# A change to a kernel

A Trainium2 kernel in raw Bass. Each change is traced through the code before it is run; then its result is given, and at the end why.

## The inputs

From the reference program:

~~~python
kernel_name = 'mk_xattn_ffn_d2_seqx_r8_c8d6c7'
~~~

The reference program's inputs, by name, type and shape:

~~~text
x: float32 [8, 256, 128]
ctx_1024: float32 [8, 64, 128]
mask_Bx1x1xS2_ik0: int32 [8, 1, 1, 64]
mask_1x1xSxS2_ik0: int32 [1, 1, 256, 64]
L0_xattn_Wq: float32 [128, 128]
L0_xattn_Wk: float32 [128, 128]
L0_xattn_Wv: float32 [128, 128]
L0_xattn_Wp: float32 [128, 128]
L0_xattn_bp: float32 [128]
L0_ffn_Wg: float32 [128, 16]
L0_ffn_bg: float32 [16]
L0_ffn_bias: float32 [16]
L0_ffn_W1: float32 [16, 128, 256]
L0_ffn_b1: float32 [16, 256]
L0_ffn_W2: float32 [16, 256, 128]
L0_ffn_b2: float32 [16, 128]
L1_xattn_Wq: float32 [128, 128]
L1_xattn_bq: float32 [128]
L1_xattn_Wk: float32 [128, 128]
L1_xattn_bk: float32 [128]
L1_xattn_Wv: float32 [128, 128]
L1_xattn_bv: float32 [128]
L1_ffn_Wg: float32 [128, 8]
L1_ffn_W1: float32 [8, 128, 512]
L1_ffn_b1: float32 [8, 512]
L1_ffn_W2: float32 [8, 512, 128]
L1_ffn_b2: float32 [8, 128]
~~~

## The kernel

This version passes the check below. Parts that the changes do not touch are left out, as marked.

~~~python
from contextlib import ExitStack
import concourse.bass as bass
from concourse import mybir
ALU = mybir.AluOpType
ACT = mybir.ActivationFunctionType
AX = mybir.AxisListType
F32 = mybir.dt.float32
BF16 = mybir.dt.bfloat16
I32 = mybir.dt.int32
U32 = mybir.dt.uint32
P = 128
B, S, D = 8, 256, 128
S2 = 64
H, DH = 16, 8
TOK = B * S
NT = TOK // P
QT = S // P
NC = H // 2
SCALE = DH ** -0.5
EPS = 1e-5
Q_PART = [0, 0, 0, 1, 1, 2]
K_PART = [0, 1, 2, 0, 1, 0]
NP = len(Q_PART)
KR = NP * 2 * DH
# ... lines 25 to 29 left out
U = 8
# ... lines 31 to 34 left out
ROW = D + 1
# ... lines 36 to 38 left out
def tensors(nc, ctx):
    m = Named()
    def sb(name, shape, dt=F32):
        return ctx.enter_context(nc.sbuf_tensor(name, shape, dt))
    m.ident = sb("ident", [P, P])
    m.identb = sb("identb", [P, P], BF16)
# ... lines 45 to 47 left out
    m.sel = sb("sel", [80, NC, P], BF16)
    m.hmask = sb("hmask", [KR, 2])
# ... lines 50 to 55 left out
    m.vb = [sb(f"vb{L}", [P, B, NC, 32]) for L in (0, 1)]
    m.kst = sb("kst", [KR, B, NC, 2, S2], BF16)
    m.wp = sb("wp", [P, P])
# ... lines 59 to 67 left out
    m.w2_0 = sb("w2_0", [P, 2, E0N * D])
    m.b1_0 = sb("b1_0", [P, E0N, 2])
    m.b2_0 = sb("b2_0", [P, E0N * D])
    m.b1_1 = sb("b1_1", [P, E1N, 4])
    m.x = sb("x", [P, NT, D])
# ... lines 73 to 77 left out
    m.krep = sb("krep", [KR, NC, B, S2], BF16)
# ... lines 79 to 82 left out
    m.subT = sb("subT", [S2, S])
    m.live = sb("live", [P, B, S], BF16)
    m.mb = sb("mb", [S2, B, S], BF16)
# ... lines 86 to 93 left out
    m.xn = sb("xn", [P, 2, QT, D])
    m.xnT = sb("xnT", [P, 2, S])
    m.qf = sb("qf", [P, 2, S])
    m.qr = sb("qr", [P, 2, S])
# ... lines 98 to 104 stand in the diff
    m.oT = sb("oT", [P, 2, 2, S])
    m.rec = sb("rec", [P, 2, 2 * NC, 2])
    m.att = sb("att", [P, 2, 2 * NC, 2, DH])
    m.attT = sb("attT", [P, 2, S])
    m.xl = sb("xl", [P, 2, 2, QT, ROW])
    m.xlT = sb("xlT", [P, 2, S])
# ... lines 111 to 139 left out
    m.xbT = sb("xbT", [P, 2, S])
    m.hb = sb("hb", [P, 2, F0])
    m.hT = sb("hT", [P, 2, 4 * S])
    m.yb = sb("yb", [P, 8, D])
    m.w1b = sb("w1b", [P, 2, F0])
    m.place = sb("place", [P, NB0], I32)
    m.ps = [ctx.enter_context(nc.psum_tensor(f"ps{i}", [P, 512], F32)) for i in range(8)]
    m.w1_1 = m.w1_0[:, :].rearrange("p (e f) -> p e f", e=E1N)
    m.w2_1 = m.w2_0[:, :, :].rearrange("p g (e d) -> p (g e d)", e=E0N).rearrange("p (e g d) -> p e g d", e=E1N, g=4)
    m.b2_1 = m.b2_0[:, 0:E1N * D]
# ... lines 150 to 159 left out
def mixture_kernel(nc, a, out):
    with ExitStack() as ctx:
# ... lines 162 to 164 left out
        ys = [nc.dram_tensor(f"ys{L}", [2 * TOK, D], F32).ap() for L in (0, 1)]
        PA, PT_, PO, PM, PJ, PG = m.ps[0:2], m.ps[2:4], m.ps[4], m.ps[5], m.ps[6], m.ps[7]
        sem = Named()
        sem.in_q = ctx.enter_context(nc.semaphore("in_q"))
        sem.in_l1 = ctx.enter_context(nc.semaphore("in_l1"))
        sem.in_small = ctx.enter_context(nc.semaphore("in_small"))
        sem.zero_ok = ctx.enter_context(nc.semaphore("zero_ok"))
        sem.vb_ok = ctx.enter_context(nc.semaphore("vb_ok"))
        sem.sub_ok = ctx.enter_context(nc.semaphore("sub_ok"))
        sem.xp_ok = ctx.enter_context(nc.semaphore("xp_ok"))
        sem.mb_ok = ctx.enter_context(nc.semaphore("mb_ok"))
        sem.v0_ok = ctx.enter_context(nc.semaphore("v0_ok"))
        sem.mb0_ok = ctx.enter_context(nc.semaphore("mb0_ok"))
        sem.in_const = ctx.enter_context(nc.semaphore("in_const"))
        sem.in_ctx = ctx.enter_context(nc.semaphore("in_ctx"))
        sem.in_mask = ctx.enter_context(nc.semaphore("in_mask"))
        sem.in_ffn = ctx.enter_context(nc.semaphore("in_ffn"))
        sem.in_w1 = ctx.enter_context(nc.semaphore("in_w1"))
        sem.filled = ctx.enter_context(nc.semaphore("filled"))
        sem.v_step = ctx.enter_context(nc.semaphore("v_step"))
        sem.a_step = ctx.enter_context(nc.semaphore("a_step"))
        sem.g_step = ctx.enter_context(nc.semaphore("g_step"))
        sem.ctx_ps = ctx.enter_context(nc.semaphore("ctx_ps"))
        sem.ctx_ok = ctx.enter_context(nc.semaphore("ctx_ok"))
        sem.k_ps = ctx.enter_context(nc.semaphore("k_ps"))
        sem.k_split = ctx.enter_context(nc.semaphore("k_split"))
        sem.krep_in = ctx.enter_context(nc.semaphore("krep_in"))
        sem.kst_ok = ctx.enter_context(nc.semaphore("kst_ok"))
        sem.v_ps = ctx.enter_context(nc.semaphore("v_ps"))
        sem.v_ok = ctx.enter_context(nc.semaphore("v_ok"))
        sem.sub_ps = ctx.enter_context(nc.semaphore("sub_ps"))
        sem.keep_ok = ctx.enter_context(nc.semaphore("keep_ok"))
        sem.live_ps = ctx.enter_context(nc.semaphore("live_ps"))
        sem.live_ok = ctx.enter_context(nc.semaphore("live_ok"))
        sem.var1 = ctx.enter_context(nc.semaphore("var1"))
        sem.guess1 = ctx.enter_context(nc.semaphore("guess1"))
        sem.xn_ok = ctx.enter_context(nc.semaphore("xn_ok"))
        sem.xn_ps = ctx.enter_context(nc.semaphore("xn_ps"))
        sem.xnT_ok = ctx.enter_context(nc.semaphore("xnT_ok"))
        sem.q_ps = ctx.enter_context(nc.semaphore("q_ps"))
        sem.qf_ok = ctx.enter_context(nc.semaphore("qf_ok"))
        sem.qh_ok = ctx.enter_context(nc.semaphore("qh_ok"))
        sem.qr_ok = ctx.enter_context(nc.semaphore("qr_ok"))
        sem.qm_ok = ctx.enter_context(nc.semaphore("qm_ok"))
        sem.ql_ok = ctx.enter_context(nc.semaphore("ql_ok"))
        sem.a_ps = ctx.enter_context(nc.semaphore("a_ps"))
        sem.mx_ok = ctx.enter_context(nc.semaphore("mx_ok"))
        sem.mx_ps = ctx.enter_context(nc.semaphore("mx_ps"))
        sem.rm_ok = ctx.enter_context(nc.semaphore("rm_ok"))
        sem.t_ps = ctx.enter_context(nc.semaphore("t_ps"))
        sem.pT_ok = ctx.enter_context(nc.semaphore("pT_ok"))
        sem.o_ps = ctx.enter_context(nc.semaphore("o_ps"))
        sem.oT_ok = ctx.enter_context(nc.semaphore("oT_ok"))
        sem.on_ps = ctx.enter_context(nc.semaphore("on_ps"))
        sem.att_ok = ctx.enter_context(nc.semaphore("att_ok"))
        sem.at_ps = ctx.enter_context(nc.semaphore("at_ps"))
        sem.attT_ok = ctx.enter_context(nc.semaphore("attT_ok"))
        sem.pj_ps = ctx.enter_context(nc.semaphore("pj_ps"))
        sem.x1_ok = ctx.enter_context(nc.semaphore("x1_ok"))
        sem.var2 = ctx.enter_context(nc.semaphore("var2"))
        sem.guess2 = ctx.enter_context(nc.semaphore("guess2"))
        sem.xl_ok = ctx.enter_context(nc.semaphore("xl_ok"))
        sem.xl2_ok = ctx.enter_context(nc.semaphore("xl2_ok"))
        sem.xl_ps = ctx.enter_context(nc.semaphore("xl_ps"))
        sem.xlT_ok = ctx.enter_context(nc.semaphore("xlT_ok"))
        sem.lg_ps = ctx.enter_context(nc.semaphore("lg_ps"))
        sem.lg_ok = ctx.enter_context(nc.semaphore("lg_ok"))
        sem.oh_ok = ctx.enter_context(nc.semaphore("oh_ok"))
        sem.rank_ps = ctx.enter_context(nc.semaphore("rank_ps"))
        sem.slot_ok = ctx.enter_context(nc.semaphore("slot_ok"))
        sem.cnt_ps = ctx.enter_context(nc.semaphore("cnt_ps"))
        sem.gate_d = ctx.enter_context(nc.semaphore("gate_d"))
        sem.gate_e = ctx.enter_context(nc.semaphore("gate_e"))
        sem.gate_ok = ctx.enter_context(nc.semaphore("gate_ok"))
        sem.table_ok = ctx.enter_context(nc.semaphore("table_ok"))
        sem.pad_ok = ctx.enter_context(nc.semaphore("pad_ok"))
        sem.padded = ctx.enter_context(nc.semaphore("padded"))
        sem.mbc_ok = ctx.enter_context(nc.semaphore("mbc_ok"))
        sem.bx_ps = ctx.enter_context(nc.semaphore("bx_ps"))
        sem.bxT_ok = ctx.enter_context(nc.semaphore("bxT_ok"))
        sem.place_ok = ctx.enter_context(nc.semaphore("place_ok"))
        sem.bh_ps = ctx.enter_context(nc.semaphore("bh_ps"))
        sem.bw_ok = ctx.enter_context(nc.semaphore("bw_ok"))
        sem.bh_ok = ctx.enter_context(nc.semaphore("bh_ok"))
        sem.by_ps = ctx.enter_context(nc.semaphore("by_ps"))
        sem.by_ok = ctx.enter_context(nc.semaphore("by_ok"))
        sem.ex_ps = ctx.enter_context(nc.semaphore("ex_ps"))
        sem.exT_ok = ctx.enter_context(nc.semaphore("exT_ok"))
        sem.eh_ps = ctx.enter_context(nc.semaphore("eh_ps"))
        sem.ehT_ok = ctx.enter_context(nc.semaphore("ehT_ok"))
        sem.ey_ps = ctx.enter_context(nc.semaphore("ey_ps"))
        sem.ey_ok = ctx.enter_context(nc.semaphore("ey_ok"))
        sem.eb_in = ctx.enter_context(nc.semaphore("eb_in"))
        sem.xo_ok = ctx.enter_context(nc.semaphore("xo_ok"))
        sem.stored = ctx.enter_context(nc.semaphore("stored"))
# ... lines 260 to 266 stand in the diff
        EN = [E0N, E1N]
        block = ctx.enter_context(nc.Block())
        def wait(eng, which, value):
            if not isinstance(value, int) or value > 0:
                eng.wait_ge(which, value)
        def eight(engine, table, j, top):
# ... lines 273 to 279 stand in the diff
                        stage(L, i + lead, *more)
        def store(sp, b):
            sp.wait_ge(sem.xo_ok, b + 1)
            sp.dma_start(out.rearrange("b s d -> (b s) d")[b * S:(b + 1) * S, :].rearrange("(t p) d -> p t d", p=P),
                         m.x[:, 2 * b:2 * b + 2, :]).then_inc(sem.stored, 16)
        @block.sync
        def _(sp):
            for dst, src in ((m.ident[:], a["c_ident"]),
                             (m.ctxr[:], a["ctx_1024"].rearrange("b k d -> (b k) d").rearrange("(t p) d -> p t d", p=P)),
                             (wk[0][:], a["L0_xattn_Wk"]), (wv[0][:], a["L0_xattn_Wv"])):
                sp.dma_start(dst, src).then_inc(sem.in_ctx, 16)
            def load_x(g):
                sp.dma_start(m.x[:, 4 * g:4 * g + 4, :], a["x"].rearrange("b s d -> (b s) d")[2 * g * S:2 * (g + 1) * S, :]
# ... lines 293 to 295 left out
            def ffn_weights(L, b):
                E, EE = slice(2 * b, 2 * b + 2), 2 * b
                for dst, src in ((m.w1_0[:, EE * F0:(EE + 2) * F0].rearrange("p (e f) -> p e f", e=2), a["L0_ffn_W1"][E].rearrange("e d f -> d e f")),
                                 (m.w2_0[:, 0, EE * D:(EE + 2) * D].rearrange("p (e d) -> p e d", e=2), a["L0_ffn_W2"][E, 0:P, :].rearrange("e f d -> f e d")),
                                 (m.w2_0[:, 1, EE * D:(EE + 2) * D].rearrange("p (e d) -> p e d", e=2), a["L0_ffn_W2"][E, P:2 * P, :].rearrange("e f d -> f e d")),
                                 (m.b2_0[:, EE * D:(EE + 2) * D], a["L0_ffn_b2"][E].rearrange("e d -> (e d)").partition_broadcast(P))):
                    sp.dma_start(dst, src).then_inc(sem.in_ffn, 16)
            def fill(L, b):
                if b == 0:
                    sp.wait_ge(sem.in_const, 16 * 8)
                    sp.wait_ge(sem.zero_ok, 1)
                    sp.dma_start(xs0[PAD0:PAD0 + P, :], m.padrow[:, 0:ROW]).then_inc(sem.filled, 16)
                sp.dma_start(xs1[b * REG1 + CAP:b * REG1 + 2 * CAP, :].rearrange("(p r) d -> p (r d)", r=2),
                             m.padrow[:]).then_inc(sem.filled, 16)
                if b % 2:
                    i = b // 2
                    sp.dma_start(ys[1][i * 1024:(i + 1) * 1024, :].rearrange("(p r) d -> p (r d)", r=8),
                                 m.zero).then_inc(sem.filled, 16)
            def k_rows(L):
                for i, part in enumerate(K_PART):
                    sp.wait_ge(sem.k_split, 3 * L + part + 1)
                    if i == 0 and L == 1:
                        sp.wait_ge(sem.kst_ok, 1)
                    sp.dma_start(m.krep[16 * i:16 * i + 16, :, :, :].rearrange("r c b k -> r c (b k)"),
                                 [m.kh, m.km, m.kl][part][:, :]).then_inc(sem.krep_in, 16)
            k_rows(0)
            load_x(1)
# ... lines 323 to 333 stand in the diff
                    for done in back[L]:
                        sp.wait_ge(done, 16 * (NB0 if L == 0 else 2 * E1N) // len(back[L]))
                if n >= 2:
                    sp.wait_ge(sem.mbc_ok, n - 1)
                for k in range(2):
# ... lines 339 to 351 stand in the diff
                sp.dma_start(xs0[bass.ds(r, P), :], m.padrow[:, 0:ROW]).then_inc(sem.padded, 16)
            sp.wait_ge(sem.table_ok, 1)
            for done in sent[0]:
                sp.wait_ge(done, 16 * NT)
            sp.wait_ge(sem.padded, 16 * E0N)
            sp.wait_ge(sem.filled, 16 * (1 + E1N + 4))
            def load_block(j, u, wait):
# ... lines 359 to 361 left out
                if wait is not None:
                    sp.wait_ge(sem.place_ok, wait)
                sp.dma_start(m.xb[:, u, :], xs0[bass.ds(r, P), :]).then_inc(xb_in[u], 16)
            row = []
# ... lines 366 to 383 stand in the diff
            for e in range(E1N):
                if e >= 4:
                    sp.wait_ge(back[1][e % 4], 32 * (e // 4))
                r = sp.value_load(m.blk_r[0:1, e:e + 1], min_val=0, max_val=E1N * REG1 - CAP)
                for h in range(2):
                    sp.dma_start(m.xb[:, 2 * (e % 4) + h, :], xs1[bass.ds(r + h * P, P), :]).then_inc(xb_in[e % 4], 16)
            for b in range(B):
                back_rows(1, b)
# ... lines 392 to 396 left out
        def _(pe):
            mm = pe.matmul
            pe.wait_ge(sem.in_ctx, 16 * 4)
            for t in range(4):
                i = pe.transpose(PA[0][:, t * P:(t + 1) * P], m.ctxr[:, t, :], m.ident[:])
            i.then_inc(sem.ctx_ps, 1)
            pe.wait_ge(sem.ctx_ok, 1)
            mm(PA[1][:, :], wk[0][:], m.ctxT[:]).then_inc(sem.k_ps, 1)
            for L in (0, 1):
                if L == 1:
                    pe.wait_ge(sem.in_l1, 16 * 6)
                for g in range(2):
                    if L == 1:
                        pe.wait_ge(sem.v_ok, g + 1)
                    for b in range(4):
                        i = mm(PT_[g][:, b * P:(b + 1) * P], m.ctxD[:, 4 * g + b, :], wv[L][:])
                    i.then_inc(sem.v_ps, 1)
            pe.wait_ge(sem.keep_ok, 1)
            for t in range(2):
                i = pe.transpose(PG[0:S2, t * P:(t + 1) * P], m.mf[:, t, :], m.ident[:])
            i.then_inc(sem.sub_ps, 1)
            def masks_and_keys():
                pe.wait_ge(sem.k_split, 1)
                pe.wait_ge(sem.keep_ok, 2)
                pe.wait_ge(sem.qr_ok, 1)
                for g in range(4):
                    mm([PA[0], PA[1], PO, PJ][g][:], m.onesb[0:S2, :], m.keep[:, 2 * g:2 * g + 2, :]).then_inc(sem.live_ps, 1)
                pe.wait_ge(sem.v_ok, 4)
# ... lines 425 to 439 stand in the diff
            def q_product(L, b):
                n = B * L + b
# ... lines 442 to 457 stand in the diff
                if L == 1:
# ... lines 459 to 474 stand in the diff
                if u == 0:
                    pe.wait_ge(sem.rm_ok, n + 1)
                if 4 * n + u >= 2:
                    pe.wait_ge(sem.pT_ok, 4 * n + u - 1)
# ... lines 479 to 485 stand in the diff
                n = B * L + b
                if n == 0 or n == B:
                    pe.wait_ge(sem.v_ok, 2 * L + 2)
# ... lines 489 to 491 left out
                for c in range(NC):
                    r = 32 * (c % 4)
                    i = mm(PO[r:r + 32, (c // 4) * S:(c // 4 + 1) * S], vb[L][:, b, c, :], m.pT[:, c, :])
                i.then_inc(sem.o_ps, 1)
            def o_transpose(L, b):
                n = B * L + b
                pe.wait_ge(sem.oT_ok, n + 1)
                for t in range(QT):
                    for g in range(2):
                        i = pe.transpose(PO[:, (2 * t + g) * P:(2 * t + g + 1) * P], m.oT[:, n % 2, g, t * P:(t + 1) * P], m.ident[:])
# ... lines 502 to 533 stand in the diff
                i.then_inc(sem.lg_ps, 1)
# ... lines 535 to 540 stand in the diff
                mm(o[0], m.onesb[:], m.s2[:, (b + 2) % 3, :, 0:EN[L]], start=False, stop=True, skip_group_check=True)
                mm(o[1], m.upper[:], oh[1], start=False, stop=False, skip_group_check=True)
                mm(o[1], m.onesb[:], m.s1[:, n % 2, :, 0:EN[L]], start=False, stop=True, skip_group_check=True).then_inc(sem.rank_ps, 1)
            def counts(L):
# ... lines 545 to 563 stand in the diff
                    wait(pe, sem.bxT_ok, s - 1)
                    pe.wait_ge(xb_in[u], (s - u) * (16 // U) + 16)
                    pe.transpose(m.ps[u % 2][:, 0:P], m.xb[:, u, 0:D], m.ident[:]).then_inc(sem.bx_ps, 1)
                if first <= 1 <= last:
                    pe.wait_ge(sem.bxT_ok, s)
                    pe.wait_ge(sem.bw_ok, s)
                    wait(pe, sem.bh_ok, s - 2)
# ... lines 571 to 574 left out
                if first <= 2 <= last:
# ... lines 576 to 579 left out
                    wait(pe, sem.by_ok, s - 3)
                    for g in range(2):
                        i = pe.matmul(m.ps[6 + (u - 2) % 2][:, 0:D], m.hT[:, (u - 2) % 2, g * P:(g + 1) * P],
                                      m.w2_0[:, g, bass.ds(e * D, D)], start=(g == 0), stop=(g == 1))
# ... lines 584 to 587 left out
            for s in range(NB0 + 2):
                block_step(s, s % U, first=max(0, s - NB0 + 1), last=s)
            pe.wait_ge(sem.by_ok, NB0)
            steps(1, order(1))
            counts(1)
            def expert_x(e):
                pe.wait_ge(xb_in[e % 4], 16 * (NB0 // U) + 32 * (e // 4 + 1))
                if e >= 1:
                    pe.wait_ge(sem.exT_ok, e)
                for t in range(2):
                    i = pe.transpose(PM[:, t * P:(t + 1) * P], m.xb[:, 2 * (e % 4) + t, 0:D], m.ident[:])
                i.then_inc(sem.ex_ps, 1)
            def expert_h(e):
                pe.wait_ge(sem.exT_ok, e + 1)
                for g in range(4):
                    if 4 * e + g >= 4:
                        pe.wait_ge(sem.ehT_ok, 4 * e + g - 3)
                    mm(m.ps[g][:, 0:S], m.w1_1[:, e, g * P:(g + 1) * P], m.xbT[:, e % 2, :]).then_inc(sem.eh_ps, 1)
            def expert_y(e):
                if e >= 2:
                    pe.wait_ge(sem.ey_ok, e - 1)
                o = [PJ, PG][e % 2]
                pe.wait_ge(sem.ehT_ok, 4 * e + 4)
                for t in range(2):
                    for g in range(4):
                        i = mm(o[:, t * P:(t + 1) * P], m.hT[:, e % 2, g * S + t * P:g * S + (t + 1) * P], m.w2_1[:, e, g, :],
# ... lines 614 to 626 left out
        def _(dve):
# ... lines 628 to 632 left out
            tt, ts, stt, copy = dve.tensor_tensor, dve.tensor_scalar, dve.scalar_tensor_tensor, dve.tensor_copy
# ... lines 634 to 641 left out
            def keys(L):
                dve.wait_ge(sem.krep_in, 16 * NP * (L + 1))
                if L == 1:
                    dve.wait_ge(sem.t_ps, 4 * B)
# ... lines 646 to 648 left out
            def split_keys(L):
                if L == 1:
                    dve.wait_ge(sem.in_l1, 16 * 6)
                    dve.wait_ge(sem.krep_in, 16 * NP)
                dve.wait_ge(sem.k_ps, L + 1)
                then(ts(m.kf[:], [PA[1], PT_[0]][L][:], m.bk[:, 0:1] if L else 0.0, None, ALU.add))
                copy(m.kh[:], m.kf[:]).then_inc(sem.k_split, 1)
                dve.wait_ge(sem.k_split, 3 * L + 1)
                then(tt(m.kr[:], m.kf[:], m.kh[:], ALU.subtract))
                copy(m.km[:], m.kr[:]).then_inc(sem.k_split, 1)
                dve.wait_ge(sem.k_split, 3 * L + 2)
                tt(m.kl[:], m.kr[:], m.km[:], ALU.subtract).then_inc(sem.k_split, 1)
            def split_values(L):
                if L == 1:
                    dve.wait_ge(sem.in_l1, 16 * 6)
                for g in range(2):
                    dve.wait_ge(sem.v_ps, 2 * L + g + 1)
                    for h in range(2):
                        rows = slice(64 * h, 64 * h + 64)
                        src = PT_[g][rows, :].rearrange("p (b c h d) -> p b c h d", b=4, c=NC, h=2)[:, :, :, h, :]
# ... lines 669 to 675 left out
            def constants_and_live():
                dve.wait_ge(sem.in_const, 16 * 8)
                copy(m.identb[:], m.ident[:])
                copy(m.upper[:], m.upperf[:])
                for g in range(4):
                    dve.wait_ge(sem.live_ps, g + 1)
                    ts(m.live[:, 2 * g:2 * g + 2, :], [PA[0], PA[1], PO, PJ][g][:].rearrange("p (b q) -> p b q", b=2), 1.0, None,
# ... lines 683 to 690 left out
            copy(m.sel[:].rearrange("p c k -> p (c k)"), m.self32[:])
            split_values(1)
            def statistics(v, n, b, ready):
# ... lines 694 to 700 left out
                ts(ve[:, n % 2, :], mv[:, n % 2, :, 1], EPS, None, ALU.add).then_inc(ready, 1)
            def root(v, n, guess):
# ... lines 703 to 707 left out
                then(stt(r, tv, 1.5, g, ALU.add, ALU.mult))
            def combine(L, b):
                n = B * L + b
                dve.wait_ge(yl_in[n % 2], 32 * (n // 2 + 1))
                for k in range(2):
                    for t in range(QT):
                        x = m.x[:, 2 * b + t, :]
                        i = stt(x, m.yl[:, n % 2, k, t, :], m.wt[:, k, 2 * b + t:2 * b + t + 1], x, ALU.mult, ALU.add)
# ... lines 716 to 719 left out
            def statistics1(L, b):
# ... lines 721 to 727 left out
            def normal1(L, b):
                n = B * L + b
                root(0, n, sem.guess1)
                wait(dve, sem.xn_ps, n - 1)
# ... lines 732 to 735 left out
            def q_biased(L, b):
                n = B * L + b
                dve.wait_ge(sem.q_ps, n + 1)
                stt(m.qf[:, n % 2, :], PJ[:, 0:S], m.bq[:, 0:1], m.live[:, b, :], ALU.add, ALU.mult).then_inc(sem.qf_ok, 1)
            def q_rest(L, b):
                n = B * L + b
                dve.wait_ge(sem.qh_ok, n + 1)
                src = m.qf[:, n % 2, :] if L else PJ[:, 0:S]
                tt(m.qr[:, n % 2, :], src, m.qh[:, n % 2, :], ALU.subtract).then_inc(sem.qr_ok, 1)
            def q_low(L, b):
# ... lines 746 to 752 stand in the diff
                dve.wait_ge(sem.a_ps, 4 * n + u + 1)
                if u == 0:
                    wait(dve, sem.mx_ps, n - 1)
                dve.tensor_reduce(m.mx[:, n % 2, u // 2, 8 * (u % 2):8 * (u % 2) + 8],
                                  PA[u % 2][:].rearrange("p (h k) -> p h k", h=8), AX.X, ALU.max).then_inc(sem.mx_ok, 1)
            def normalise(L, b):
# ... lines 759 to 762 left out
                if L == 0:
                    wait(dve, sem.at_ps, n - 1)
                tt(m.att[:, n % 2, :, :, :], o[:, :, 0:16].rearrange("p g (h d) -> p g h d", h=2),
                   m.rec[:, n % 2, :, :].unsqueeze(3).broadcast_to([P, 16, 2, DH]), ALU.mult).then_inc(sem.att_ok, 1)
            def residual(L, b):
                n = B * L + b
                x = m.x[:, 2 * b:2 * b + 2, :]
                if L == 0:
                    dve.wait_ge(sem.pj_ps, b + 1)
                    dve.wait_ge(sem.xp_ok, b + 1)
                    add = PJ[:, 0:S].rearrange("p (t d) -> p t d", t=QT)
                else:
                    dve.wait_ge(sem.att_ok, n + 1)
                    add = m.att[:, n % 2, :, :, :].rearrange("p (t c) h d -> p t (c h d)", t=QT)
                tt(x, x, add, ALU.add).then_inc(sem.x1_ok, 1)
                dve.wait_ge(sem.x1_ok, n + 1)
                statistics(1, n, b, sem.var2)
            def normal2(L, b):
                n = B * L + b
                root(1, n, sem.guess2)
                for e in range(2):
                    if e == n % 2:
                        wait(dve, sent[L][e], 64 * (b // 2))
                if L == 1 and b < 2:
                    dve.wait_ge(sent[0][b], 16 * NT)
                wait(dve, sem.xl_ps, n - 1)
                for t in range(QT):
                    i = ts(m.xl[:, n % 2, 0, t, 0:D], m.x[:, 2 * b + t, :], m.mv[:, 1, n % 2, t, 0:1], m.rs[:, 1, n % 2, t:t + 1],
                           ALU.subtract, ALU.mult)
                i.then_inc(sem.xl_ok, 1)
            def choose(L, b):
                n, E = B * L + b, EN[L]
                dve.wait_ge(sem.lg_ps, n + 1)
                lg, src = m.lg[:, 2 * b:2 * b + 2, 0:E], PG[:, 0:2 * E].rearrange("p (t e) -> p t e", t=QT)
                then(copy(lg, src) if L else tt(lg, src, m.bgs[:].unsqueeze(1).broadcast_to([P, QT, E]), ALU.add))
# ... lines 798 to 803 left out
                wait(dve, sem.rank_ps, n - 1)
                then(tt(m.oh[:, n % 2, :, :, 0:E], m.iota_e[:, 0:E].unsqueeze(1).unsqueeze(1).broadcast_to([P, QT, 2, E]),
                        m.i8[:, 2 * b:2 * b + 2, 0:2].unsqueeze(3).broadcast_to([P, QT, 2, E]), ALU.is_equal))
                then(tt(m.s1[:, n % 2, :, 0:E], m.s2[:, (b + 2) % 3, :, 0:E], m.oh[:, n % 2, 0, :, 0:E], ALU.add))
                tt(m.s2[:, b % 3, :, 0:E], m.s1[:, n % 2, :, 0:E], m.oh[:, n % 2, 1, :, 0:E], ALU.add).then_inc(sem.oh_ok, 1)
            def places(L, b):
                n, E = B * L + b, EN[L]
                dve.wait_ge(sem.rank_ps, n + 1)
                rank = PG[:, 64:64 + 4 * E].rearrange("p (t k e) -> p t k e", t=QT, k=2)
                rt, rk, rb, ro, slf = (x[:, n % 2] for x in (m.rt, m.rk, m.rb, m.ro, m.slf))
                then(tt(rt[:, :, :, 0:E], rank, m.oh[:, n % 2, :, :, 0:E], ALU.mult))
                then(dve.tensor_reduce(rk, rt[:, :, :, 0:E], AX.X, ALU.add))
# ... lines 816 to 818 left out
                then(tt(rb, rb, m.side[:, 1 + L, :, :], ALU.add))
                dst = m.slot[:, 2 * b:2 * b + 2, :]
                idx = m.i8[:, 2 * b:2 * b + 2, 0:2]
                if L == 0:
                    stt(dst, idx, float(REG0), rb, ALU.mult, ALU.add).then_inc(sem.slot_ok, 1)
                else:
                    then(stt(slf, idx, float(REG1), rb, ALU.mult, ALU.add))
                    tt(dst, slf, ro, ALU.add).then_inc(sem.slot_ok, 1)
            def gates(L):
# ... lines 828 to 833 left out
                if L == 0:
                    then(ts(m.wb[:], m.wc[:], 1.0, None, ALU.add))
                    then(dve.reciprocal(w0, m.wb[:]))
                    then(tt(w1, m.wc[:], w0, ALU.mult))
                else:
                    then(dve.tensor_reduce(m.wb[:], m.wa[:], AX.X, ALU.add))
                    then(dve.reciprocal(m.we[:], m.wb[:]))
                    then(tt(m.wc[:], m.wc[:], m.we[:], ALU.mult))
                    then(stt(m.wb[:], m.we[:], 1e-9, m.wc[:], ALU.add, ALU.add))
# ... lines 843 to 845 left out
            def table(L):
                dve.wait_ge(sem.cnt_ps, L + 1)
                E = EN[L]
                then(copy(m.cnt[0:1, :, 0:E], PG[0:1, 0:2 * E].rearrange("p (k e) -> p k e", k=2)))
                c0, c1, ie = m.cnt[0:1, 0, 0:E], m.cnt[0:1, 1, 0:E], m.iota_e[0:1, 0:E]
                r = [m.tb[0:1, i, 0:E] for i in range(8)]
                if L == 1:
                    then(ts(r[0], c0, float(CAP), float(CAP), ALU.min, ALU.add))
                    stt(m.blk_r[0:1, 0:E], ie, float(REG1), r[0], ALU.mult, ALU.add).then_inc(sem.table_ok, 1)
                    return
                then(ts(r[0], c0, float(UP0), None, ALU.add))
                stt(m.pad_r[0:1, :], ie, float(REG0), r[0], ALU.mult, ALU.add).then_inc(sem.pad_ok, 1)
                then(stt(m.toi[:], c0, float(P - 1), c1, ALU.add, ALU.add))
                then(ts(m.tot[:], m.toi[:], 7, None, ALU.logical_shift_right))
                then(copy(r[1], m.tot[:]))
                then(dve.memset(r[2], 1.0))
                then(dve.tensor_tensor_scan(r[3], r[2], r[1], 0.0, ALU.mult, ALU.add))
                then(tt(r[4], r[3], r[1], ALU.subtract))
                then(stt(r[5], ie, float(REG0), c1, ALU.mult, ALU.subtract))
                then(stt(r[6], r[4], float(-P), r[5], ALU.mult, ALU.add))
                over = [1, NB0, E0N]
                then(tt(m.tc[:], r[3].unsqueeze(1).broadcast_to(over), m.grid[:], ALU.is_le))
                then(dve.tensor_reduce(m.be[:], m.tc[:], AX.X, ALU.add))
                then(tt(m.tc[:], m.be[:].unsqueeze(2).broadcast_to(over), ie.unsqueeze(1).broadcast_to(over), ALU.is_equal))
                then(tt(m.td[:], m.tc[:], r[6].unsqueeze(1).broadcast_to(over), ALU.mult))
                then(dve.tensor_reduce(m.br[:], m.td[:], AX.X, ALU.add))
                then(stt(m.bs[:], m.grid[:, :, 0], float(P), m.br[:], ALU.mult, ALU.add))
                then(ts(m.br[:], m.be[:], float(E0N), 1e8, ALU.is_ge, ALU.mult))
                then(stt(m.bs[:], m.bs[:], float(UP0), m.br[:], ALU.add, ALU.add))
# ... lines 875 to 891 stand in the diff
            keys(1)
            def block_step(s, u, first=0, last=2):
                if first <= 0:
                    if s % 8 == 0:
                        expert.extend(eight(mybir.EngineType.DVE, m.blk_e, s, E0N - 1))
                    wait(dve, sem.bh_ps, s - 1)
                    copy(m.w1b[:, u % 2, :], m.w1_0[:, bass.ds(expert[s] * F0, F0)]).then_inc(sem.bw_ok, 1)
                    dve.wait_ge(sem.bx_ps, s + 1)
                    copy(m.place[:, s:s + 1], m.xb[:, u, D:ROW].bitcast(I32)).then_inc(sem.place_ok, 1)
                if first <= 2 <= last:
                    e = expert[s - 2]
                    v = (u - 2) % U
                    dve.wait_ge(sem.by_ps, s - 1)
                    wait(dve, back[0][v], (s - 2 - v) * (16 // U))
                    dve.tensor_tensor(m.yb[:, v, :], m.ps[6 + (u - 2) % 2][:, 0:D],
                                      m.b2_0[:, bass.ds(e * D, D)], ALU.add).then_inc(sem.by_ok, 1)
# ... lines 908 to 910 left out
            for s in range(NB0 + 2):
                block_step(s, s % U, first=max(0, s - NB0 + 1), last=s)
            steps(1, order(1))
# ... lines 914 to 916 left out
            for e in range(E1N):
# ... lines 918 to 920 left out
                for t in range(2):
                    i = tt(m.yb[:, 2 * (e % 4) + t, :], [PJ, PG][e % 2][:, t * P:(t + 1) * P], m.b2_1[:, e * D:(e + 1) * D], ALU.add)
# ... lines 923 to 927 left out
        def _(act):
            fn = act.activation
            def copy(o, i):
                return fn(o, i, ACT.Copy)
# ... lines 932 to 939 left out
            def guess1(L, b):
                guess(0, B * L + b, sem.guess1, sem.var1)
            def guess2(L, b):
                guess(1, B * L + b, sem.guess2, sem.var2)
            def xnT(L, b):
                n = B * L + b
                act.wait_ge(sem.xn_ps, n + 1)
                wait(act, sem.q_ps, n - 1)
                copy(m.xnT[:, n % 2, :], PM[:, 0:S]).then_inc(sem.xnT_ok, 1)
            def q_high(L, b):
# ... lines 950 to 956 stand in the diff
                act.wait_ge(sem.qr_ok, n + 1)
                copy(m.qm[:, n % 2, :], m.qr[:, n % 2, :]).then_inc(sem.qm_ok, 1)
            def maxima(L, b):
                n = B * L + b
                act.wait_ge(sem.mx_ps, n + 1)
# ... lines 962 to 968 stand in the diff
                if u == 0:
                    wait(act, sem.o_ps, n)
                fn(m.pT[:, 2 * u:2 * u + 2, :].rearrange("p c q -> p (c q)"), PT_[u % 2][:], ACT.Exp, scale=SCALE).then_inc(sem.pT_ok, 1)
            def sums(L, b):
                n = B * L + b
                act.wait_ge(sem.o_ps, n + 1)
                wait(act, sem.on_ps, n - 1)
                copy(m.oT[:, n % 2, :, :].rearrange("p g q -> p (g q)"), PO[:]).then_inc(sem.oT_ok, 1)
            def attT(L, b):
                act.wait_ge(sem.at_ps, b + 1)
                wait(act, sem.pj_ps, b - 1)
                copy(m.attT[:, b % 2, :], PM[:, 0:S]).then_inc(sem.attT_ok, 1)
            def xlT(L, b):
                n = B * L + b
                act.wait_ge(sem.xl_ps, n + 1)
# ... lines 984 to 992 stand in the diff
                    fn(m.wa[:], m.wa[:], ACT.Exp)
                fn(m.wc[:], m.wd[:], ACT.Exp).then_inc(sem.gate_e, 1)
            act.preload_act_table_set("natural_log_exp_and_others")
            for dst, src in ((m.upperf[:], a["c_upper"]), (m.self32[:], a["c_sel"]), (m.hmask[:], a["c_hmask"]),
                             (m.iota_e[:], a["c_iota"]), (m.ids[:], a["c_ids"]), (m.side[:], a["c_side"]),
                             (m.padrow[:], a["c_pad"]), (m.grid[:], a["c_grid"])):
                act.dma_start(dst, src).then_inc(sem.in_const, 16)
            act.dma_start(m.mi[:], a["mask_1x1xSxS2_ik0"].rearrange("a b q k -> (a b q) k").rearrange("(t p) k -> p t k", p=P)).then_inc(sem.in_mask, 16)
            act.dma_start(m.pi[:], a["mask_Bx1x1xS2_ik0"]).then_inc(sem.in_mask, 16)
            for dst, src in ((wv[1][:], a["L1_xattn_Wv"]), (wk[1][:], a["L1_xattn_Wk"]), (wq[1][:], a["L1_xattn_Wq"]),
                             (m.bk[:], a["L1_xattn_bk"]), (m.bq[:], a["L1_xattn_bq"]),
                             (m.bv[:], a["L1_xattn_bv"].partition_broadcast(P))):
                act.dma_start(dst, src).then_inc(sem.in_l1, 16)
            for dst, src in ((m.wp[:], a["L0_xattn_Wp"]), (m.bp[:], a["L0_xattn_bp"].partition_broadcast(P)),
# ... lines 1007 to 1009 left out
                act.dma_start(dst, src).then_inc(sem.in_small, 16)
            act.wait_ge(sem.sub_ps, 1)
            copy(m.subT[:], PG[0:S2, 0:S]).then_inc(sem.sub_ok, 1)
            steps(0, order(0))
            gates(0)
            def block_step(s, u, first=0, last=1):
                if first <= 0:
                    act.wait_ge(sem.bx_ps, s + 1)
                    wait(act, sem.bh_ps, s - 1)
                    copy(m.xbT[:, u % 2, 0:P], m.ps[u % 2][:, 0:P]).then_inc(sem.bxT_ok, 1)
                if first <= 1 <= last:
# ... lines 1021 to 1024 left out
                    wait(act, sem.by_ps, s - 3)
# ... lines 1026 to 1031 left out
            for s in range(NB0 + 1):
                block_step(s, s % U, first=max(0, s - NB0 + 1), last=s)
            steps(1, order(1))
            gates(1)
            def expert_x(e):
                act.wait_ge(sem.ex_ps, e + 1)
                wait(act, sem.eh_ps, 4 * (e - 1))
                copy(m.xbT[:, e % 2, :], PM[:, 0:S]).then_inc(sem.exT_ok, 1)
            expert_x(0)
            for e in range(E1N):
                for g in range(4):
                    act.wait_ge(sem.eh_ps, 4 * e + g + 1)
                    if g == 0:
                        wait(act, sem.ey_ps, e - 1)
                    fn(m.hT[:, e % 2, g * S:(g + 1) * S], m.ps[g][:, 0:S], ACT.Gelu_apprx_tanh,
# ... lines 1047 to 1050 left out
        def _(pool):
            def send(L):
                for b in range(B):
                    n = B * L + b
                    xl = m.xl[:, n % 2]
# ... lines 1056 to 1058 left out
                    pool.tensor_copy(xl[:, 1, :, 0:D], xl[:, 0, :, 0:D])
                    pool.tensor_copy(xl[:, :, :, D:ROW].bitcast(I32).rearrange("p k t o -> p k (t o)"),
                                     m.ids[:, 2 * b:2 * b + 2, :].rearrange("p t k -> p k t")).then_inc(sem.g_step, 1)
                    pool.wait_ge(sem.g_step, n + 1)
                    pool.wait_ge(sem.slot_ok, n + 1)
# ... lines 1064 to 1082 left out
            pool.wait_ge(sem.sub_ok, 1)
# ... lines 1084 to 1088 left out
            pool.tensor_scalar(m.keep[:], m.keep[:], -1.0, None, ALU.add).then_inc(sem.mb0_ok, 1)
# ... lines 1090 to 1093 left out
            def add_bias(b):
                pool.wait_ge(sem.xn_ok, b + 1)
                x = m.x[:, 2 * b:2 * b + 2, :]
                pool.tensor_tensor(x, x, m.bp[:].unsqueeze(1).broadcast_to([P, QT, D]), ALU.add).then_inc(sem.xp_ok, 1)
# ... lines 1098 to 1145 left out
    for L in (0, 1):
# ... lines 1147 to 1161 left out
~~~

## The check

Each version is built for the chip and then run in the instruction-level simulator with its race detector on. The run must end, and the outputs must be finite and agree with the reference within bounds. A version can fail by a data race, a semaphore race, a deadlock, NaN or inf, wrong values, a read of memory that it has not written, or a refusal by the build. The simulator fills memory that was never written with NaN and refuses most reads of bytes that still belong to an earlier tile.

## Change 1, to the kernel above

~~~diff
--- before.py
+++ after.py
@@ -98,7 +98,7 @@
     m.qh = sb("qh", [P, 2, S], BF16)
     m.qm = sb("qm", [P, 2, S], BF16)
     m.ql = sb("ql", [P, 2, S], BF16)
-    m.qst = sb("qst", [KR, 2, NC, S], BF16)
+    m.qst = sb("qst", [KR, 3, NC, S], BF16)
     m.mx = sb("mx", [P, 2, QT, H], BF16)
     m.rm = sb("rm", [80, 2, S], BF16)
     m.pT = sb("pT", [P, NC, S])
@@ -260,7 +260,7 @@
         def sems(name, n):
             return [ctx.enter_context(nc.semaphore(f"{name}{i}")) for i in range(n)]
         in_x = sems("in_x", 4)
-        qst_in, yl_in, xb_in = sems("qst_in", 2), sems("yl_in", 2), sems("xb_in", U)
+        qst_in, yl_in, xb_in = sems("qst_in", 3), sems("yl_in", 2), sems("xb_in", U)
         sent = [sems("sent_a", 2), sems("sent_b", 2)]
         back = [sems("back_a", U), sems("back_b", 4)]
         wq, wk, wv, vb = m.wq, m.wk, m.wv, m.vb
@@ -273,7 +273,7 @@
             return nc.values_load_multi_w_load_instructions(
                 table[0:1, j:j + 8], engines=[engine], min_val=0, max_val=top,
                 skip_runtime_bounds_check_because="table() bounds them")[1]
-        def steps(L, order, first=-2, end=B + 1):
+        def steps(L, order, first=-3, end=B + 2):
             for i in range(first, end):
                 for stage, lead, *more in order:
                     if 0 <= i + lead < B:
@@ -323,11 +323,11 @@
             def q_rows(L, b):
                 n = B * L + b
                 src, ready = [m.qh, m.qm, m.ql], [sem.qh_ok, sem.qm_ok, sem.ql_ok]
-                if n >= 2:
-                    sp.wait_ge(sem.t_ps, 4 * (n - 1))
+                if n >= 3:
+                    sp.wait_ge(sem.t_ps, 4 * (n - 2))
                 for i, part in enumerate(Q_PART):
                     sp.wait_ge(ready[part], n + 1)
-                    sp.dma_start(m.qst[16 * i:16 * i + 16, n % 2, :, :], src[part][:, n % 2, :]).then_inc(qst_in[n % 2], 16)
+                    sp.dma_start(m.qst[16 * i:16 * i + 16, n % 3, :, :], src[part][:, n % 2, :]).then_inc(qst_in[n % 3], 16)
             def back_rows(L, b):
                 n = B * L + b
                 if b == 0:
@@ -339,13 +339,11 @@
                     sp.dma_start(m.yl[:, n % 2, k, :, :],
                                  ys[L][k * TOK + b * S:k * TOK + (b + 1) * S, :].rearrange("(t p) d -> p t d", p=P)
                                  ).then_inc(yl_in[n % 2], 16)
-            steps(0, [(q_rows, 1)], end=1)
+            steps(0, [(q_rows, 2)], end=-1)
             k_rows(1)
             load_x(2)
             load_x(3)
-            ffn_weights(0, 0)
-            steps(0, [(q_rows, 1), (ffn_weights, 0), (fill, 0)], first=1)
-            fill(0, 0)
+            steps(0, [(q_rows, 2), (ffn_weights, 0), (fill, 0)], first=-1)
             sp.wait_ge(sem.pad_ok, 1)
             for e in range(E0N):
                 r = sp.value_load(m.pad_r[0:1, e:e + 1], min_val=0, max_val=PAD0)
@@ -366,18 +364,14 @@
             for j in range(NB0):
                 load_block(j, j % U, j - U + 1 if j >= U else None)
             sp.wait_ge(sem.by_ok, NB0)
+            def first_results(L, b):
+                back_rows(0, b)
             def expert_weights(L, e):
                 sp.dma_start(m.w1_1[:, e, :], a["L1_ffn_W1"][e]).then_inc(sem.in_w1, 16)
                 sp.dma_start(m.w2_1[:, e, :, :], a["L1_ffn_W2"][e].rearrange("(c p) d -> p c d", p=P)).then_inc(sem.in_w1, 16)
                 if e == 0:
                     sp.dma_start(m.b2_1, a["L1_ffn_b2"].rearrange("e d -> (e d)").partition_broadcast(P)).then_inc(sem.in_w1, 16)
-            for i in range(-2, B + 1):
-                if 0 <= i + 2 < B:
-                    back_rows(0, i + 2)
-                if 0 <= i + 1 < B:
-                    q_rows(1, i + 1)
-                if 0 <= i < B:
-                    expert_weights(1, i)
+            steps(1, [(first_results, 3), (q_rows, 2), (expert_weights, 0)])
             sp.wait_ge(sem.table_ok, 2)
             for done in sent[1]:
                 sp.wait_ge(done, 16 * NT)
@@ -425,15 +419,15 @@
                 mm(PT_[0][:, :], wk[1][:], m.ctxT[:]).then_inc(sem.k_ps, 1)
                 pe.wait_ge(sem.live_ok, 4)
                 pe.wait_ge(sem.k_split, 4)
+            read = {"PM": None, "PJ": None, "PG": (sem.sub_ok, 1)}
+            def after_read(bank):
+                if read[bank]:
+                    pe.wait_ge(read[bank][0], read[bank][1])
             def xn_transpose(L, b):
                 n = B * L + b
                 pe.wait_ge(sem.xn_ok, n + 1)
-                if L == 0 and b >= 2:
-                    pe.wait_ge(sem.attT_ok, b - 1)
-                if n >= 2:
-                    pe.wait_ge(sem.xlT_ok, n - 2)
-                if n >= 1:
-                    pe.wait_ge(sem.xnT_ok, n)
+                after_read("PM")
+                read["PM"] = (sem.xnT_ok, n + 1)
                 for t in range(QT):
                     i = pe.transpose(PM[:, t * P:(t + 1) * P], m.xn[:, n % 2, t, :], m.ident[:])
                 i.then_inc(sem.xn_ps, 1)
@@ -442,16 +436,14 @@
                 if n == 0:
                     pe.wait_ge(sem.in_q, 16)
                 pe.wait_ge(sem.xnT_ok, n + 1)
-                if n >= 1:
-                    pe.wait_ge(sem.qr_ok, n)
-                if L == 0 and b >= 2:
-                    pe.wait_ge(sem.x1_ok, b - 1)
+                after_read("PJ")
+                read["PJ"] = (sem.qr_ok, n + 1)
                 mm(PJ[:, 0:S], wq[L][:], m.xnT[:, n % 2, :]).then_inc(sem.q_ps, 1)
             def scores(L, b, u):
                 n, t, g = B * L + b, u // 2, u % 2
                 if u == 0:
                     pe.wait_ge(sem.kst_ok, L + 1)
-                    pe.wait_ge(qst_in[n % 2], 16 * NP * (n // 2 + 1))
+                    pe.wait_ge(qst_in[n % 3], 16 * NP * (n // 3 + 1))
                 if 4 * n + u >= 2:
                     pe.wait_ge(sem.mx_ok, 4 * n + u - 1)
                 o = PA[u % 2]
@@ -459,16 +451,16 @@
                     mm(o[:, :], m.mb[:, b, t * P:(t + 1) * P], m.sel[0:S2, 0:4, :], start=True, stop=False,
                        skip_group_check=True)
                 for c in range(4):
-                    i = mm(o[:, c * P:(c + 1) * P], m.qst[:, n % 2, 4 * g + c, t * P:(t + 1) * P],
+                    i = mm(o[:, c * P:(c + 1) * P], m.qst[:, n % 3, 4 * g + c, t * P:(t + 1) * P],
                            m.kst[:, b, 4 * g + c, :, :], start=(L == 0), stop=True, skip_group_check=True)
                 i.then_inc(sem.a_ps, 1)
             def max_transpose(L, b):
                 n = B * L + b
                 pe.wait_ge(sem.mx_ok, 4 * n + 4)
-                if n >= 2:
-                    pe.wait_ge(sem.slot_ok, n - 1)
+                after_read("PG")
+                read["PG"] = (sem.rm_ok, n + 1)
                 for t in range(QT):
-                    i = pe.transpose(PG[:, :].bitcast(BF16)[64:64 + H, t * P:(t + 1) * P], m.mx[:, n % 2, t, :], m.identb[:])
+                    i = pe.transpose(PG[:, :].bitcast(BF16)[64:64 + H, S + t * P:S + (t + 1) * P], m.mx[:, n % 2, t, :], m.identb[:])
                 i.then_inc(sem.mx_ps, 1)
             def scores_T(L, b, u):
                 n = B * L + b
@@ -479,7 +471,7 @@
                 for c in range(2):
                     o = PT_[u % 2][:, c * S:(c + 1) * S]
                     mm(o, m.sel[:, 2 * u + c, :], m.rm[:, n % 2, :], start=(c == 0), stop=False, skip_group_check=True)
-                    i = mm(o, m.kst[:, b, 2 * u + c, :, :], m.qst[:, n % 2, 2 * u + c, :], start=False, stop=True,
+                    i = mm(o, m.kst[:, b, 2 * u + c, :, :], m.qst[:, n % 3, 2 * u + c, :], start=False, stop=True,
                            skip_group_check=True)
                 i.then_inc(sem.t_ps, 1)
             def values(L, b):
@@ -502,32 +494,32 @@
                 i.then_inc(sem.on_ps, 1)
             def att_transpose(L, b):
                 pe.wait_ge(sem.att_ok, b + 1)
-                pe.wait_ge(sem.xnT_ok, b + 1 if b == B - 1 else b + 2)
-                if b >= 1:
-                    pe.wait_ge(sem.xlT_ok, b)
+                after_read("PM")
+                read["PM"] = (sem.attT_ok, b + 1)
                 for t in range(QT):
                     i = pe.transpose(PM[:, t * P:(t + 1) * P], m.att[:, b % 2, 8 * t:8 * t + 8, :, :], m.ident[:])
                 i.then_inc(sem.at_ps, 1)
             def project(L, b):
                 pe.wait_ge(sem.in_small, 16 * 8)
                 pe.wait_ge(sem.attT_ok, b + 1)
-                pe.wait_ge(sem.qr_ok, b + 1 if b == B - 1 else b + 2)
+                after_read("PJ")
+                read["PJ"] = (sem.x1_ok, b + 1)
                 for t in range(QT):
                     i = mm(PJ[:, t * P:(t + 1) * P], m.attT[:, b % 2, t * P:(t + 1) * P], m.wp[:])
                 i.then_inc(sem.pj_ps, 1)
             def xl_transpose(L, b):
                 n = B * L + b
                 pe.wait_ge(sem.xl_ok, n + 1)
-                pe.wait_ge(sem.xnT_ok, B * L + min(b + 2, B - 1) + 1)
-                if L == 0:
-                    pe.wait_ge(sem.attT_ok, b + 1)
+                after_read("PM")
+                read["PM"] = (sem.xlT_ok, n + 1)
                 for t in range(QT):
                     i = pe.transpose(PM[:, t * P:(t + 1) * P], m.xl[:, n % 2, 0, t, 0:D], m.ident[:])
                 i.then_inc(sem.xl_ps, 1)
             def router(L, b):
                 n = B * L + b
                 pe.wait_ge(sem.xlT_ok, n + 1)
-                pe.wait_ge(sem.rm_ok, B * L + min(b + 1, B - 1) + 1)
+                after_read("PG")
+                read["PG"] = (sem.oh_ok, n + 1)
                 for t in range(QT):
                     o = PG[:, t * EN[L]:(t + 1) * EN[L]]
                     i = mm(o, m.xlT[:, n % 2, t * P:(t + 1) * P], [m.wg0, m.wg1][L][:])
@@ -535,6 +527,8 @@
             def ranks(L, b):
                 n, w = B * L + b, 2 * EN[L]
                 pe.wait_ge(sem.oh_ok, n + 1)
+                after_read("PG")
+                read["PG"] = (sem.slot_ok, n + 1)
                 o = [PG[:, 64 + t * w:64 + (t + 1) * w] for t in range(QT)]
                 oh = [m.oh[:, n % 2, t, :, 0:EN[L]] for t in range(QT)]
                 mm(o[0], m.upper[:], oh[0], start=True, stop=False, skip_group_check=True)
@@ -545,19 +539,16 @@
                 pe.wait_ge(sem.slot_ok, B * (L + 1))
                 mm(PG[:, 0:2 * EN[L]], m.onesb[:], m.s2[:, (B - 1) % 3, :, 0:EN[L]]).then_inc(sem.cnt_ps, 1)
             def order(L):
-                o = [(scores, 0, 0), (scores, 0, 1)]
+                o = [(xn_transpose, 2), (scores_T, 0, 0), (scores_T, 0, 1), (q_product, 2), (scores, 1, 0), (ranks, -2),
+                     (scores_T, 0, 2), (scores, 1, 1), (scores_T, 0, 3)]
                 if L == 0:
-                    o += [(att_transpose, -1)]
-                o += [(scores, 0, 2)]
-                if L == 0:
-                    o += [(project, -1)]
-                o += [(scores, 0, 3), (xn_transpose, 1), (q_product, 1), (max_transpose, 0), (scores_T, 0, 0),
-                      (scores_T, 0, 1), (xl_transpose, -1), (scores_T, 0, 2), (scores_T, 0, 3), (router, -1),
-                      (values, 0), (o_transpose, 0), (ranks, -1)]
-                return o
-            steps(0, order(0), end=0)
+                    o += [(att_transpose, -1), (scores, 1, 2), (project, -1), (scores, 1, 3), (values, 0)]
+                else:
+                    o += [(scores, 1, 2), (scores, 1, 3), (values, 0)]
+                return o + [(max_transpose, 1), (xl_transpose, -1), (o_transpose, 0), (router, -1)]
+            steps(0, order(0), end=-1)
             masks_and_keys()
-            steps(0, order(0), first=0)
+            steps(0, order(0), first=-1)
             counts(0)
             def block_step(s, u, first=0, last=2):
                 if first <= 0:
@@ -746,7 +737,7 @@
                 n = B * L + b
                 dve.wait_ge(sem.qm_ok, n + 1)
                 if n >= 2:
-                    dve.wait_ge(qst_in[n % 2], 16 * NP * (n // 2))
+                    dve.wait_ge(qst_in[(n - 2) % 3], 16 * NP * ((n - 2) // 3 + 1))
                 tt(m.ql[:, n % 2, :], m.qr[:, n % 2, :], m.qm[:, n % 2, :], ALU.subtract).then_inc(sem.ql_ok, 1)
             def maximum(L, b, u):
                 n = B * L + b
@@ -875,17 +866,16 @@
                 then(ts(m.blk_r[:, 0:NB0], m.bs[:], float(PAD0), None, ALU.min))
                 ts(m.blk_e[:, 0:NB0], m.be[:], float(E0N - 1), None, ALU.min).then_inc(sem.table_ok, 1)
             def order(L):
-                o = [(maximum, 0, 0), (maximum, 0, 1), (normal1, 1), (maximum, 0, 2), (residual, -1), (maximum, 0, 3)]
-                if L == 1:
-                    o += [(q_biased, 1)]
-                return o + [(q_rest, 1), (normal2, -1), (q_low, 1), (statistics1, 2), (choose, -1), (normalise, 0), (places, -1)]
-            steps(0, order(0), end=0)
+                o = [(normalise, -1)] + ([(q_biased, 2)] if L == 1 else []) + [(q_rest, 2), (choose, -2), (q_low, 2)]
+                return o + [(maximum, 1, 0), (maximum, 1, 1), (places, -2), (residual, -1), (maximum, 1, 2), (normal2, -1),
+                            (maximum, 1, 3), (statistics1, 3), (normal1, 3)]
+            steps(0, order(0), end=-1)
             constants_and_live()
             keys(0)
             split_keys(1)
             dve.wait_ge(sem.in_small, 16 * 8)
             tt(m.bgs[:], m.bg0[:, 0, :], m.bg0[:, 1, :], ALU.add)
-            steps(0, order(0), first=0)
+            steps(0, order(0), first=-1)
             gates(0)
             table(0)
             dve.memset(m.s2[:, 2, :, :], 0.0)
@@ -950,7 +940,7 @@
                 n = B * L + b
                 act.wait_ge(sem.qf_ok if L else sem.q_ps, b + 1 if L else n + 1)
                 if n >= 2:
-                    act.wait_ge(qst_in[n % 2], 16 * NP * (n // 2))
+                    act.wait_ge(qst_in[(n - 2) % 3], 16 * NP * ((n - 2) // 3 + 1))
                 copy(m.qh[:, n % 2, :], m.qf[:, n % 2, :] if L else PJ[:, 0:S]).then_inc(sem.qh_ok, 1)
             def q_middle(L, b):
                 n = B * L + b
@@ -962,7 +952,7 @@
                 wait(act, sem.t_ps, 4 * (n - 1))
                 if L == 1:
                     copy(m.rm[0:S2, n % 2, :], m.mb[:, b, :])
-                copy(m.rm[64:64 + H, n % 2, :], PG[:].bitcast(BF16)[64:64 + H, 0:S]).then_inc(sem.rm_ok, 1)
+                copy(m.rm[64:64 + H, n % 2, :], PG[:].bitcast(BF16)[64:64 + H, S:2 * S]).then_inc(sem.rm_ok, 1)
             def weights(L, b, u):
                 n = B * L + b
                 act.wait_ge(sem.t_ps, 4 * n + u + 1)
@@ -984,9 +974,8 @@
                 wait(act, sem.lg_ps, n - 1)
                 copy(m.xlT[:, n % 2, :], PM[:, 0:S]).then_inc(sem.xlT_ok, 1)
             def order(L):
-                o = [(attT, -1)] if L == 0 else []
-                return o + [(xnT, 1), (guess2, -1), (q_high, 1), (maxima, 0), (q_middle, 1), (weights, 0, 0), (weights, 0, 1),
-                            (xlT, -1), (weights, 0, 2), (weights, 0, 3), (guess1, 2), (sums, 0)]
+                return [(xnT, 2), (weights, 0, 0), (weights, 0, 1), (q_high, 2), (q_middle, 2), (weights, 0, 2), (weights, 0, 3)] + (
+                    [(attT, -1)] if L == 0 else []) + [(guess2, -1), (sums, 0), (maxima, 1), (xlT, -1), (guess1, 3)]
             def gates(L):
                 act.wait_ge(sem.gate_d, L + 1)
                 if L == 1:
~~~

### Trace

1. The diff, hunk by hunk.
- `m.qst` grows from 2 to 3 slots, and `qst_in` from 2 to 3 semaphores.
- `steps` now runs i = -3..9.
- `q_rows` uses slot n%3 and waits `t_ps` 4(n-2).
- The SP step lists use q_rows lead 2. The explicit `ffn_weights(0, 0)` and `fill(0, 0)` fold into the loop, and layer 1 uses `first_results` lead 3.
- On PE a build-time dictionary `read`/`after_read` replaces the fixed waits for PM, PJ and PG.
- `max_transpose` moves to bf16 columns S..2S of PG, and `maxima` reads there.
- The PE, DVE and ACT orders are rewritten: scores lead 1, xn/q lead 2, statistics and normal1 lead 3, ranks/choose/places lead -2.
- `q_low` and `q_high` wait on `qst_in[(n-2)%3]`.

2. qst reuse. q_rows(3) overwrites slot 0 after `t_ps` 4, which is scores_T(0,3). scores(0,*) precede it on PE, whose matmuls finish in program order per the Trainium skill's TensorE page. For n=15 the wait is 52, and scores_T of n=12 ends at 4·13=52. Exact.

3. qst_in counts. Each q_rows adds 6·16=96. scores(n) waits 96(n//3+1): n=0 gives 96, n=7 gives 288 on slot 1 (rows 1, 4, 7), n=15 gives 576 on slot 0 (0, 3, 6, 9, 12, 15: six). Can q_rows(n+3) increment early? It is gated by `t_ps` 4(n+1), later on PE than the wait in scores(n). No.

4. q_high/q_low of n need q_rows(n-2) done, since qh, qm and ql keep two slots. n=2 waits slot 0 ≥ 96; n=9 waits slot 1 ≥ 96·3 (rows 1, 4, 7). The next increment there is q_rows(n+1), which follows q_rows(n) on SP and so needs `ql_ok` n+1, after both waits. No semaphore race. `q_middle` follows `q_high` on ACT, so qm is covered.

5. PG layout. ffn_weights takes experts 2b, 2b+1 for b<8, so E0N=16. The router writes fp32 columns 0..31 and ranks 64..127. The transposed maxima at bf16 256..511 are fp32 128..255 in rows 64..79. The areas are disjoint. The transpose clears has_written bits, but the four ranks matmuls are consecutive on PE, and the first has start=True. Transposing bf16 pairs at even starts is legal.

6. PG order. PE trip i: ranks(i-2), max_transpose(i+1), router(i-1). ranks waits `oh_ok` of the previous router; max_transpose waits `slot_ok` of ranks(i-2); router waits `rm_ok` of i+1. When max_transpose is absent (i=7, 8), router waits `slot_ok` directly, because the dictionary records only emitted uses. When ranks is absent early on, max_transpose(0) gets `(sub_ok, 1)`. At i=9 ranks(7) waits `oh_ok` 8, then `counts` waits `slot_ok` 8.

7. PM: xn_transpose(i+2) waits `xlT_ok` of i-2, att_transpose(i-1) waits `xnT_ok`, xl_transpose(i-1) waits `attT_ok`. PJ: q_product(i+2) waits `x1_ok` of i-2, and project(i-1) waits `qr_ok` of i+2. In layer 0 `q_high` also reads PJ, but `q_rest` waits `qh_ok` first, so `qr_ok` covers both readers. Does `masks_and_keys` on PJ escape the dictionary? It waits `qr_ok` 1 before writing and `live_ok` 4 after, which closes it. The expert blocks use ps6 and ps7; PE waits `by_ok` NB0 before layer 1.

8. Start-up. Trips -3, -2: DVE makes xn 0 and 1 (`guess1` of both come from ACT in the same trips), PE makes xn_transpose(0) and q_product(0), and SP ends with q_rows(0). Then come masks and keys(0), with the L=1 key product and `k_split` 4. `split_keys(1)` needs `krep_in` 96, issued earlier. statistics1(2) at trip -1 needs load_x(1), issued before q_rows(0); statistics1(4) at trip 1 needs load_x(2), after k_rows(1), whose producers precede DVE's trip -1. No cycle.

9. Steady trip i, deadlock hunt. DVE normalise(i-1) needs o_transpose of trip i-1. q_rest(i+2) needs ACT q_high after weights 0, 1, fed by the first scores_T. PE scores(i+1,2) needs maximum(i+1,0), and scores(i+1,3) needs maximum(i+1,1); both are before residual. residual(i-1) needs project, hence attT(i-1), which follows weights(i,3); scores_T(i,3) precedes it. normal2 needs guess2 after attT. Then maximum(i+1,3), max_transpose, maxima, xlT, router. ACT `sums` needs values(i), before max_transpose; o_transpose needs sums. Every link points back in some engine's list.

10. Does Pool close a ring? `send(b)` needs `slot_ok` b+1, now from trip b+2. normal2(i-1) needs sends through i-3, whose places ran in trip i-1. residual(i-1) needs `xp_ok` i; where `add_bias` is called is left out. Even if it follows send(i-2), places(i-2) stands before residual(i-1).

11. Slots. s2: choose(b) writes b%3, last read by ranks(b-2), covered by `rank_ps` n-1. mx: `mx_ps` n-1 covers max_transpose(n-2). rm: `t_ps` 4(n-1) covers scores_T(n-2). xn: xn_transpose(n-2) by `xn_ps` n-1. pT: `o_ps` n. statistics1 and normal1 are now adjacent, so ve and rs slots are safe. The PO wait in `values` is left out; normalise(i-1) opens DVE's trip, so such a wait could not hang.

12. SP layer 1: first_results(i+3) waits `mbc_ok` i+2, a combine from trip i-2, and precedes q_rows(i+2). DVE's statistics1(i+3) then has its rows. `fill` runs eight times once each: 1+8+4=13 matches `16 * (1 + E1N + 4)`, with E1N=8. fill(0,0) now sits before q_rows(3) and needs `zero_ok`, whose producer is not printed. Earlier it stood after all q_rows, so a producer placed late would now hang. It was formerly waited at the end only; this stays a residual risk.

13. Space: qst adds 8·256·2 = 4096 bytes per partition. The full total cannot be formed; the large printed buffers sum to roughly 130 KiB of about 208.

14. Weighing. No fault is found. The riskiest new access is PG shared between maxima, logits and ranks at new leads, closed by `after_read("PG")` in each writer. Unseen points are `zero_ok` and Pool's call order. The forecast is a pass.

Verdict before the run: it passes the check (chance of passing: 84 in 100).

### Result

The version passed the check.

## Why change 1 passed

A near version failed with a data race:

~~~text
PsumBankConflict: PSUM bank conflict (core 0): Activation READ(ps7) and the earlier PE WRITE(ps7) both use PSUM bank 7, partitions 64-95, and nothing orders them: the earlier instruction is PE instruction #152 and engine Activation is only synchronized with PE instructions through #150.
Prior Instruction I-1436 :  PE Matmult out=[dt.float32@ps7_set+384:[[512, 128], [1, 128]]] in=[dt.float32@ident_set:[[128, 128], [1, 128]], dt.float32@xl_set+129:[[1032, 128], [1, 128]]] start_tensor_calc=True stop_tensor_calc=True is_transpose=True tile_size=(128, 128) tile_position=(0, 0)  update:S[xl_ps]++1
[cut]
~~~

From that version to this one (the hunks that bear on the fault; 5 others are left out):

~~~diff
--- before.py
+++ after.py
@@ -420,8 +420,13 @@
                 pe.wait_ge(sem.live_ok, 4)
                 pe.wait_ge(sem.k_split, 4)
+            read = {"PM": None, "PJ": None, "PG": (sem.sub_ok, 1)}
+            def after_read(bank):
+                if read[bank]:
+                    pe.wait_ge(read[bank][0], read[bank][1])
             def xn_transpose(L, b):
                 n = B * L + b
                 pe.wait_ge(sem.xn_ok, n + 1)
-                wait(pe, sem.xnT_ok, n)
+                after_read("PM")
+                read["PM"] = (sem.xnT_ok, n + 1)
                 for t in range(QT):
                     i = pe.transpose(PM[:, t * P:(t + 1) * P], m.xn[:, n % 2, t, :], m.ident[:])
@@ -452,5 +458,6 @@
                 n = B * L + b
                 pe.wait_ge(sem.mx_ok, 4 * n + 4)
-                wait(pe, sem.rm_ok, n)
+                after_read("PG")
+                read["PG"] = (sem.rm_ok, n + 1)
                 for t in range(QT):
                     i = pe.transpose(PG[:, :].bitcast(BF16)[64:64 + H, S + t * P:S + (t + 1) * P], m.mx[:, n % 2, t, :], m.identb[:])
@@ -488,26 +495,30 @@
             def att_transpose(L, b):
                 pe.wait_ge(sem.att_ok, b + 1)
-                wait(pe, sem.attT_ok, b)
+                after_read("PM")
+                read["PM"] = (sem.attT_ok, b + 1)
                 for t in range(QT):
-                    i = pe.transpose(PM[:, S + t * P:S + (t + 1) * P], m.att[:, b % 2, 8 * t:8 * t + 8, :, :], m.ident[:])
+                    i = pe.transpose(PM[:, t * P:(t + 1) * P], m.att[:, b % 2, 8 * t:8 * t + 8, :, :], m.ident[:])
                 i.then_inc(sem.at_ps, 1)
             def project(L, b):
                 pe.wait_ge(sem.in_small, 16 * 8)
                 pe.wait_ge(sem.attT_ok, b + 1)
-                wait(pe, sem.x1_ok, b)
+                after_read("PJ")
+                read["PJ"] = (sem.x1_ok, b + 1)
                 for t in range(QT):
-                    i = mm(PJ[:, S + t * P:S + (t + 1) * P], m.attT[:, b % 2, t * P:(t + 1) * P], m.wp[:])
+                    i = mm(PJ[:, t * P:(t + 1) * P], m.attT[:, b % 2, t * P:(t + 1) * P], m.wp[:])
                 i.then_inc(sem.pj_ps, 1)
             def xl_transpose(L, b):
                 n = B * L + b
                 pe.wait_ge(sem.xl_ok, n + 1)
-                wait(pe, sem.xlT_ok, n)
+                after_read("PM")
+                read["PM"] = (sem.xlT_ok, n + 1)
                 for t in range(QT):
-                    i = pe.transpose(PG[:, S + t * P:S + (t + 1) * P], m.xl[:, n % 2, 0, t, 0:D], m.ident[:])
+                    i = pe.transpose(PM[:, t * P:(t + 1) * P], m.xl[:, n % 2, 0, t, 0:D], m.ident[:])
                 i.then_inc(sem.xl_ps, 1)
             def router(L, b):
                 n = B * L + b
                 pe.wait_ge(sem.xlT_ok, n + 1)
-                wait(pe, sem.oh_ok, n)
+                after_read("PG")
+                read["PG"] = (sem.oh_ok, n + 1)
                 for t in range(QT):
                     o = PG[:, t * EN[L]:(t + 1) * EN[L]]
@@ -956,10 +968,10 @@
                 act.wait_ge(sem.at_ps, b + 1)
                 wait(act, sem.pj_ps, b - 1)
-                copy(m.attT[:, b % 2, :], PM[:, S:2 * S]).then_inc(sem.attT_ok, 1)
+                copy(m.attT[:, b % 2, :], PM[:, 0:S]).then_inc(sem.attT_ok, 1)
             def xlT(L, b):
                 n = B * L + b
                 act.wait_ge(sem.xl_ps, n + 1)
                 wait(act, sem.lg_ps, n - 1)
-                copy(m.xlT[:, n % 2, :], PG[:, S:2 * S]).then_inc(sem.xlT_ok, 1)
+                copy(m.xlT[:, n % 2, :], PM[:, 0:S]).then_inc(sem.xlT_ok, 1)
             def order(L):
                 return [(xnT, 2), (weights, 0, 0), (weights, 0, 1), (q_high, 2), (q_middle, 2), (weights, 0, 2), (weights, 0, 3)] + (
~~~

The easiest place to break is bank PG (ps7), shared by `max_transpose`, `router` and `ranks`, and read by ACT's `maxima`. On PE, `max_transpose(i+1)` is followed directly by `xl_transpose(i-1)`. ACT's `maxima` waits for `mx_ps` (its other wait, `t_ps` of `4 * (n - 1)`, is for an earlier stage), so it is ordered after the maxima transposes but not against whatever PE writes to PG next.

In the near version `xl_transpose` wrote `PG[:, S + t * P:...]`, and the only wait on that bank's readers was `wait(pe, sem.xlT_ok, n)`, not `rm_ok`. The message fits: the PE write at `ps7_set+384` updates `xl_ps` as #152, and ACT, synchronized through #150, reads partitions 64-95. The ACT reader is unnamed but likely `maxima`, which reads rows 64 to 79. The columns do not overlap: these two transposes write fp32 columns 256 to 511, and the maxima lie in bf16 columns 256 to 511, which are fp32 columns 128 to 255.

Here `xl_transpose` writes PM behind `after_read("PM")`. The next PG writer, `router`, calls `after_read("PG")`, which waits `rm_ok` of the latest `max_transpose`. `max_transpose`, `router` and `ranks` each record their own reader, so the wait follows issue order.

The deciding rule is bank × quadrant, not address. It is on the Trainium skill's PSUM page, and the message reports bank 7, partitions 64-95. The page makes such a collision a hardware error on trn2; the near version on a chip was not run.

The trace in hindsight. The forecast was right. Step 6 decided it: it followed PG through `ranks`, `max_transpose` and `router` and found each writer waiting on the previous reader; step 7 did the same for PM and PJ. Step 5's disjoint columns alone would not protect a bank; step 6's waits do. Left-out lines carried part of step 10 (where `add_bias` is called), step 11 (the PO wait in `values`) and step 12 (the producer of `zero_ok`, the call of `combine`). The pass settles for the simulator that none of these hangs. Step 13's 130 KiB is a rough sum; the build's acceptance settles that the space suffices.

To carry over. When stages that share a PSUM bank are reordered or moved between banks, list the bank's writers in the new issue order and check that each waits for the reader of the write just before it, whichever stage that was and whichever columns it used.
